# A change to a kernel

A Trainium2 kernel in raw Bass. Each change is traced through the code before it is run; then its result is given, and at the end why.

## The inputs

From the reference program:

~~~python
kernel_name = 'mk_macaron_d1_jaxref_r4_c7fbf4'
~~~

The reference program's inputs, by name, type and shape:

~~~text
L0_attn_hidden_states: float32 [8, 512, 256]
L0_attn_Wq: float32 [256, 256]
L0_attn_bq: float32 [256]
L0_attn_Wk: float32 [256, 256]
L0_attn_bk: float32 [256]
L0_attn_Wv: float32 [256, 256]
L0_attn_bv: float32 [256]
L0_ffn_gamma1: float32 [256]
L0_ffn_Wq: float32 [256, 256]
L0_ffn_bq: float32 [256]
L0_ffn_Wdown: float32 [256, 64]
L0_ffn_bdown: float32 [64]
L0_ffn_Wup: float32 [64, 512]
L0_ffn_bup: float32 [512]
L0_ffn_Wo: float32 [256, 256]
L0_ffn_bo: float32 [256]
L0_ffn_gamma2: float32 [256]
L0_ffn_Wg: float32 [256, 8]
L0_ffn_bg: float32 [8]
L0_ffn_We: float32 [8, 256, 256]
~~~

## The kernel

This version passes the check below. Parts that the changes do not touch are left out, as marked.

~~~python
from contextlib import ExitStack
import concourse.bass as bass
from concourse import mybir
F32 = mybir.dt.float32
F32R = mybir.dt.float32r
ALU = mybir.AluOpType
ACT = mybir.ActivationFunctionType
AX = mybir.AxisListType
P = 128
# ... lines 10 to 115 stand in the diff
    units = 2 * NT * B
    opening = [("stats",), ("rstd",)] + [("xs", i) for i in range(NT)]
    front = [("hT", 0), ("hT", 1), ("qk", 0), ("qk", 1), ("qk", 2), ("qk", 3), ("v", 0), ("v", 1)]
# ... lines 119 to 156 left out
class Chain:
    def __init__(self, sem):
        self.sem, self.n = sem, 0
    def step(self, ins):
        self.n += 1
        ins.then_inc(self.sem, 1)
def macaron(nc, a, out):
    x_dram = a["L0_attn_hidden_states"]
    B, S, D = x_dram.shape
    NT = S // P
    KC = D // P
    L = a["L0_ffn_Wdown"].shape[1]
    E = a["L0_ffn_We"].shape[0]
    H, HD = 16, D // 16
    G = 8
    GD = D // G
    T4 = P // HD // 2
    NR = 32
    HALF = P // 2
    WIN = 3 * H
# ... lines 177 to 180 left out
    with ctx:
        def sem(name):
            return ctx.enter_context(nc.semaphore(name))
        def sbt(scope, name, shape, dt=F32):
            return scope.enter_context(nc.sbuf_tensor(name, shape, dt))
        psum = ctx.enter_context(nc.psum_tensor("psum", [P, 8, BANK], F32))
# ... lines 187 to 194 left out
        wo = sbt(ctx, "wo", [P, 2, KC, D], F32R)
# ... lines 196 to 198 left out
        we = sbt(ctx, "we", [P, 2, KC, E, D], F32R)
# ... lines 200 to 209 left out
        l_we = [sem(f"l_we{k}") for k in range(KC)]
# ... lines 211 to 215 left out
        (s_hT, s_hT_hi, s_hT_lo, s_down, s_la_hi, s_la_lo) = (
            sem(n) for n in ("s_hT", "s_hT_hi", "s_hT_lo", "s_down", "s_la_hi", "s_la_lo"))
        s_q, s_q_turned, s_kv, s_kv_turned = (sem(n) for n in ("s_q", "s_q_turned", "s_kv", "s_kv_turned"))
        s_kvx = {w: sem("s_kvx" + w) for w in "VPA"}
        (s_score, s_sub, s_exp, s_rc, s_pT, s_at, s_attend, s_on) = (
            sem(n) for n in ("s_score", "s_sub", "s_exp", "s_rc", "s_pT", "s_at", "s_attend", "s_on"))
        s_onT, s_ot = sem("s_onT"), sem("s_ot")
        (s_oT, s_oT_hi, s_oT_lo, s_x1p, s_wo, s_x1, s_sq, s_ms, s_rms2, s_xh, s_xs2) = (
            sem(n) for n in ("s_oT", "s_oT_hi", "s_oT_lo", "s_x1p", "s_wo", "s_x1", "s_sq", "s_ms", "s_rms2", "s_xh", "s_xs2"))
        (s_h2T, s_h2_hi, s_h2_lo, s_gl, s_gT, s_gTT, s_gsub, s_gexp, s_gate) = (
            sem(n) for n in ("s_h2T", "s_h2_hi", "s_h2_lo", "s_gl", "s_gT", "s_gTT", "s_gsub", "s_gexp", "s_gate"))
        s_em, s_ev, s_y, s_xi = (sem(n) for n in ("s_em", "s_ev", "s_y", "s_xi"))
# ... lines 228 to 237 left out
        def open_with_bias(e, bank, at, times):
            lo, n = at
            e.matmul(psum[:, bank, 0:times * n].rearrange("p (t n) -> p t n", t=times), ones2[:, :],
                     bias[:, lo:lo + n].unsqueeze(1).to_broadcast([P, times, n]), start=True, stop=False, skip_group_check=True)
        def three(hl, i, w):
            cols = slice(i * P, (i + 1) * P)
            return [(hl[:, x, k, cols], w[:, y, k]) for k in range(KC) for x, y in THREE]
# ... lines 245 to 251 stand in the diff
                raw = sb("bn_raw", [P, NT, 6])
                mv = [sb(f"mv{n}", [P, NT, 2]) for n in range(4)]
                rs = [sb(f"rs{n}", [P, 4, NT]) for n in range(4)]
                xs = sb("xs", [P, NT, D])
                hT = sb("hT", [P, 2, KC, S], F32R)
# ... lines 257 to 260 left out
                ex = [sb(f"ex{n}", [P, BANK]) for n in range(2)]
                mx = [sb(f"mx{n}", [P, NR]) for n in range(2)]
                sm = [sb(f"sm{n}", [P, NR]) for n in range(2)]
                rc = [sb(f"rc{n}", [P, NR]) for n in range(3)]
                at = [sb(f"at{n}", [P, NR // 2, WIN]) for n in range(2)]
                on = sb("on", [P, BANK])
                ot = [sb(f"ot{n}", [P, 2, D]) for n in range(2)]
                oT = sb("oT", [P, 2, KC, S], F32R)
                x1 = sb("x1", [P, NT, D])
                xs2 = sb("xs2", [P, NT, D])
# ... lines 271 to 276 left out
                gate = [sb(f"gate{n}", [P, NT, E]) for n in range(2)]
                y = sb("y", [P, 4, D])
                negm = [sb(f"negm{n}", [P, 2, NT]) for n in range(4)]
                we_raw = [kvx[1][:, k * NR // KC:(k + 1) * NR // KC].rearrange("p r w t d -> p (r w t d)").rearrange(
# ... lines 281 to 293 left out
                def freed_by(piece):
                    name, n = piece[0], piece[1]
                    k, job = 2 * (k0 + n), k0 + n + 1
                    c = 2 * k0 + n + 1
                    if name == "hT":
                        return s_hT_lo, k + piece[2] + 1
                    if name == "down":
                        return s_la_lo, job
                    if name == "q":
                        return s_q_turned, k + piece[2] + 1
                    if name == "kv":
                        return s_kv_turned, k + piece[2] + 1
                    if name == "scores":
                        return s_sub, c
                    if name == "turn_probs":
                        return s_at, c
                    if name == "attend":
                        return s_on, c
                    if name == "turn_out":
                        return s_ot, c
                    if name == "oT":
                        return s_oT_lo, k + piece[2] + 1
                    if name == "wo":
                        return s_x1, k + piece[2] + 1
                    if name == "h2T":
                        return s_h2_lo, k + piece[2] + 1
# ... lines 320 to 331 stand in the diff
                            for j in range(4):
                                pi = 4 * a4 + j
                                for u in range(2):
                                    rows = slice(u * HALF, (u + 1) * HALF)
                                    ins = e.matmul(psum[32 * j:32 * j + 32, 3 + u, a4 * HALF:(a4 + 1) * HALF],
                                                   left[rows, pi, half * H:half * H + 2 * H], right[rows, 2 * pi + half, w, :, :],
# ... lines 338 to 344 stand in the diff
                            e.wait_ge(*before[piece])
                        b = bank_of.get(piece)
                        if name == "hT":
                            kk = piece[2]
# ... lines 349 to 354 left out
                        elif name == "down":
                            if k == 0:
                                e.wait_ge(s_lo, 1)
                            e.wait_ge(s_hT_lo, 2 * k + 2)
                            terms = [(wd[:, y_, kk, :], hT[:, x_, kk, :]) for kk in range(KC) for x_, y_ in THREE]
                            product(e, psum[:, b, :], terms).then_inc(s_down, 1)
                        elif name == "q":
                            p = piece[2]
                            if k == 0 and p == 0:
                                e.wait_ge(s_consts_dve, 3)
                                e.wait_ge(s_lo, 3)
                            open_with_bias(e, b, BQ, 2)
                            for i in (2 * p, 2 * p + 1):
                                ins = product(e, psum[:, b, (i % 2) * D:(i % 2 + 1) * D], three(hT, i, wq), True)
                            ins.then_inc(s_q, 1)
                        elif name == "kv":
# ... lines 371 to 378 left out
                            ins.then_inc(s_kv, 1)
                        elif name == "scores":
                            c, cg = s, 2 * k0 + s
                            if c == 0:
                                e.wait_ge(s_pad, 5 * (phase + 1))
                            for w in "VPA":
                                e.wait_ge(s_kvx[w], cg + 1)
                            windows(e, qc[c % 3], kvx[c % 2], 0).then_inc(s_score, 1)
                        elif name == "turn_probs":
                            c, cg = s, 2 * k0 + s
# ... lines 389 to 392 left out
                        elif name == "attend":
                            c, cg = s, 2 * k0 + s
                            e.wait_ge(s_at, cg + 1)
                            windows(e, at[c % 2], kvx[c % 2], 1).then_inc(s_attend, 1)
                        elif name == "turn_out":
                            c, cg = s, 2 * k0 + s
# ... lines 399 to 402 left out
                        elif name == "oT":
                            kk = piece[2]
# ... lines 405 to 419 left out
                        elif name == "h2T":
                            kk = piece[2]
# ... lines 422 to 436 left out
                        elif name == "expert":
# ... lines 438 to 448 left out
                            product(e, psum[:, u % 3, :], three(h2[s % 2], i, we[:, :, :, 2 * n:2 * n + 2, :])).then_inc(s_em, 1)
# ... lines 450 to 453 left out
                def dve_program(e):
                    own = dve_own
                    def split_lo(dst_lo, src, dst_hi, load, count, hi):
                        e.wait_ge(load, count)
                        e.wait_ge(s_hi, hi)
                        e.tensor_tensor(dst_lo, src, dst_hi.bitcast(F32), ALU.subtract).then_inc(s_lo, 1)
                    if phase == 0:
                        e.wait_ge(s_const, 1)
                        own.step(e.tensor_reduce(mask8[:, :], ident[:, :].rearrange("p (t c) -> p t c", c=HD), AX.X, ALU.add))
                        e.wait_ge(own.sem, own.n)
                        e.tensor_tensor(mask4[:, :], mask8[:, 0:T4], mask8[:, T4:], ALU.add).then_inc(s_consts_dve, 1)
# ... lines 465 to 471 stand in the diff
                        m, r, nm = mv[s % 4], rs[s % 4], negm[s % 4]
                        if name == "stats":
                            if phase == 0:
                                e.wait_ge(l_x[s], 16)
                            else:
# ... lines 477 to 482 stand in the diff
                            e.wait_ge(own.sem, own.n)
                            for i in range(NT):
                                ins = e.bn_aggr(m[:, i, :], raw[:, i, :])
                            own.step(ins)
                            e.wait_ge(own.sem, own.n)
                            e.tensor_scalar(r[:, 3, :], m[:, :, 1], LN_EPS, None, ALU.add).then_inc(s_stat, 1)
                        elif name == "rms1":
# ... lines 490 to 494 left out
                            e.tensor_scalar(r[:, 3, :], r[:, 3, :], RMS_EPS, None, ALU.add).then_inc(s_var2, 1)
                        elif name == "scaled":
                            e.wait_ge(s_rms1, k + 1)
                            own.step(e.tensor_tensor(r[:, 2, :], r[:, 1, :], r[:, 0, :], ALU.mult))
                            e.wait_ge(own.sem, own.n)
                            own.step(e.scalar_tensor_tensor(out=nm[:, 0, :], in0=m[:, :, 0], scalar=-1.0, in1=r[:, 2, :],
                                                            op0=ALU.mult, op1=ALU.mult))
# ... lines 502 to 535 stand in the diff
                                e.wait_ge(s_score, 2 * k + p - 2)
                            e.wait_ge(s_q, 2 * k + p + 1)
# ... lines 538 to 544 stand in the diff
                                for w in "VPA":
                                    e.wait_ge(s_kvx[w], 2 * k + p - 2)
                            e.wait_ge(s_kv, 2 * k + p + 1)
                            kv = psum[:, 3:5, :].rearrange("p b (g w d) -> p w b g d", w=2, d=HD)
                            e.transpose(kvc[n][:, :, 0, :].rearrange("p r h -> p h r"),
# ... lines 550 to 578 stand in the diff
                                e.wait_ge(s_onT, cg)
                            e.wait_ge(s_rc, cg + 1)
                            e.wait_ge(s_attend, cg + 1)
                            for u in range(2):
# ... lines 583 to 589 stand in the diff
                            e.wait_ge(s_onT, cg + 1)
# ... lines 591 to 630 stand in the diff
                            e.wait_ge(own.sem, own.n)
                            own.step(e.reciprocal(gs[:, 2, :], gs[:, 1, :]))
                            e.wait_ge(own.sem, own.n)
# ... lines 634 to 643 stand in the diff
                            e.wait_ge(s_em, 16 * k0 + u + 1)
                            for w in range(2):
                                if n or w:
                                    e.wait_ge(s_ev, done + w)
                                else:
                                    e.wait_ge(s_xh, k + 1)
                                e.scalar_tensor_tensor(out=xi, in0=psum[:, u % 3, w * D:(w + 1) * D],
                                                       scalar=gate[s % 2][:, i, 2 * n + w:2 * n + w + 1], in1=xi,
                                                       op0=ALU.mult, op1=ALU.add).then_inc(s_ev, 1)
                def expand(e, c, who, emit):
                    cg = 2 * k0 + c
# ... lines 655 to 659 left out
                    else:
                        e.wait_ge(s_attend, cg - 1)
                    e.wait_ge(s_q_turned, cg + 1)
                    e.wait_ge(s_kv_turned, cg + 1)
# ... lines 664 to 669 left out
                def act_program(e):
                    own = act_own
                    def split_hi(dst, src, load, count):
                        e.wait_ge(load, count)
# ... lines 674 to 716 stand in the diff
                            e.wait_ge(s_pT, cg + 1)
# ... lines 718 to 730 stand in the diff
                            e.wait_ge(s_x1, 2 * k + p + 1)
                            for i in (2 * p, 2 * p + 1):
                                ins = e.activation(xs2[:, i, :], x1[:, i, :], ACT.Square, accum_out=ssq[s % 2][:, i:i + 1])
                            ins.then_inc(s_sq, 1)
                        elif name == "xs2":
                            e.wait_ge(s_rms2, k + 1)
# ... lines 737 to 764 stand in the diff
                                e.wait_ge(s_xi, 4 * k + i)
                            e.wait_ge(s_gate, k + 1)
                            e.wait_ge(s_em, 16 * k0 + u + 1)
                            for w in range(2):
                                e.activation(y[:, n // 2 * 2 + w, :], psum[:, u % 3, w * D:(w + 1) * D], ACT.Copy,
                                             scale=gate[s % 2][:, i, 2 * n + w:2 * n + w + 1]).then_inc(s_y, 1)
                def pool_program(e):
# ... lines 772 to 781 left out
                    for q in qc:
# ... lines 783 to 789 stand in the diff
                        if name == "rstd":
                            if k == 0:
# ... lines 792 to 801 stand in the diff
                            for i in range(NT):
# ... lines 803 to 811 stand in the diff
                            e.wait_ge(s_rs, k + 1)
                            for i in range(NT):
# ... lines 814 to 820 stand in the diff
                            i = piece[2]
                            xi = X[:, s, i, :]
                            e.wait_ge(s_y, 16 * k + 4 * i + 4)
                            own.step(e.tensor_tensor(y[:, 0:2, :], y[:, 0:2, :], y[:, 2:4, :], ALU.add))
                            e.wait_ge(own.sem, own.n)
                            own.step(e.tensor_tensor(y[:, 0, :], y[:, 0, :], y[:, 1, :], ALU.add))
                            e.wait_ge(s_ev, 16 * k + 4 * i + 4)
                            e.wait_ge(own.sem, own.n)
                            e.tensor_tensor(xi, xi, y[:, 0, :], ALU.add).then_inc(s_xi, 1)
# ... lines 830 to 866 left out
                with nc.Block() as block:
                    @block.tensor
                    def _(e):
# ... lines 870 to 882 left out
        def attention():
            NQ = S // 2
            HH = G // 2
            EXR = 3
# ... lines 887 to 895 left out
                xs = sb("xs", [P, NT, D])
                hT = sb("hT", [P, 2, KC, S], F32R)
# ... lines 898 to 906 left out
                def freed_by(piece):
                    name, n = piece[0], piece[1]
                    if name == "hT":
                        return a_hT_lo, 2 * n + piece[2] + 1
                    if name == "qk":
                        return a_part, 4 * n + piece[2] + 1
                    return a_v, 2 * n + piece[2] + 1
# ... lines 914 to 1184 left out
~~~

## The check

Each version is built for the chip and then run in the instruction-level simulator with its race detector on. The run must end, and the outputs must be finite and agree with the reference within bounds. A version can fail by a data race, a semaphore race, a deadlock, NaN or inf, wrong values, a read of memory that it has not written, or a refusal by the build. The simulator fills memory that was never written with NaN and refuses most reads of bytes that still belong to an earlier tile.

## Change 1, to the kernel above

~~~diff
--- before.py
+++ after.py
@@ -10,106 +10,147 @@
 BANK = 512
 LN_EPS = 1e-5
 RMS_EPS = 1e-6
-W_BACK, W_TOK, W_FRONT = 10, 10, 11
 EXPAND = "VPAAVPAV"
 THREE = ((0, 0), (1, 0), (0, 1))
-def interleave(*lists):
-    live = [[g, n, 0] for g, n in lists if g is not None]
-    while live:
-        live.sort(key=lambda x: x[2] / x[1])
-        g = live[0]
-        g[2] += 1
-        try:
-            next(g[0])
-        except StopIteration:
-            live.pop(0)
-def ffn_plan(B, NT, KC, with_weights):
-    plan = []
-    put = lambda *piece: plan.append(piece)
-    def norm(s):
-        put("stats", s)
-        yield
-        put("rstd", s)
-        yield
-        put("rms1", s)
-        yield
-        put("scaled", s)
-    def front(s):
+RING = {"hT": ("hT_hi", "hT_lo"), "down": ("la_hi", "la_lo"), "q": ("q_turn",), "turn_probs": ("at",), "turn_out": ("out_turn",),
+        "oT": ("oT_hi", "oT_lo"), "wo": ("x1",), "h2T": ("h2_hi", "h2_lo"), "gate": ("gate_copy",), "gateT": ("gate_sub",)}
+WIDE = {"kv": ("kv_turn",), "scores": ("top",), "attend": ("mult",)}
+def ffn_steps(B, NT, KC, with_weights):
+    steps = {}
+    def put(engine, ns, step, *after):
+        steps[step] = (engine, ns, after)
+    if with_weights:
+        for n, (later, act, dve) in enumerate(((9, 450, 450), (2, 650, 720), (3, 1500, 3000), (1, 650, 720),
+                                                 (3, 650, 720), (1, 250, 250), (10, 2000, 2300), (5, 2000, 2300))):
+            put("SP", 1000 * later, ("load", n))
+            put("ACT", act, ("split_hi", n), ("load", n))
+            put("DVE", dve, ("split_lo", n), ("split_hi", n))
+    for s in range(B):
+        put("DVE", 1950, ("stats", s), ("x1_base", s - 4))
+        put("POOL", 1030, ("rstd", s), ("stats", s))
+        put("DVE", 550, ("rms1", s), ("rstd", s))
+        put("POOL", 1030, ("rms1_pow", s), ("rms1", s))
+        put("DVE", 500, ("scaled", s), ("rms1_pow", s))
+        put("POOL", 2200, ("xs", s), ("scaled", s), ("hT", s - 1, KC - 1))
         for k in range(KC):
-            put("hT", s, k)
-            yield
-        put("down", s)
-        yield
+            put("PE", 440, ("hT", s, k), ("xs", s), ("down", s - 1), ("q", s - 1, 1))
+            put("ACT", 680, ("hT_hi", s, k), ("hT", s, k))
+            put("DVE", 720, ("hT_lo", s, k), ("hT_hi", s, k))
+        put("PE", 1400, ("down", s), ("hT_lo", s, KC - 1), ("kv", s - 1, 1), ("split_lo", 0))
+        put("ACT", 690, ("la_hi", s), ("down", s))
+        put("DVE", 760, ("la_lo", s), ("la_hi", s))
         for p in range(NT // 2):
-            put("q", s, p)
-            yield
-            put("kv", s, p)
-            yield
-        if s + 1 < B:
-            yield from norm(s + 1)
-    def tokens(s):
-        for c in range(2 * s, 2 * s + 2 if s < B else 2 * s + 1):
-            if c == 0:
-                put("expand", 0)
-            if c < 2 * B:
-                put("scores", c)
-                if c == 0 and with_weights:
-                    put("split_experts")
-                yield
-            if c:
-                put("turn_probs", c - 1)
-                yield
-                put("attend", c - 1)
-            yield
-            if c + 1 < 2 * B:
-                put("expand", c + 1)
-            yield
-            if c:
-                put("turn_out", c - 1)
-            yield
-    def back(s):
-        while ("turn_out", 2 * s + 1) not in plan:
-            yield
+            c = 2 * s + p
+            put("PE", 1650, ("q", s, p), ("hT_lo", s, KC - 1), ("scores", c - 3), ("split_lo", 2))
+            put("DVE", 1160, ("q_turn", s, p), ("q", s, p))
+            put("PE", 1400, ("kv", s, p), ("la_lo", s), *((f"expand_{w}", c - 3) for w in "VPA"), ("split_lo", 3))
+            put("DVE", 2200, ("kv_turn", s, p), ("kv", s, p))
+            for w, engine, ns in (("V", "DVE", 1900), ("P", "POOL", 1450), ("A", "ACT", 2150)):
+                put(engine, ns, (f"expand_{w}", c), ("q_turn", s, p), ("kv_turn", s, p), ("attend", c - 2),
+                    ("split_lo", 7 if c else 5))
+            put("PE", 1450, ("scores", c), *((f"expand_{w}", c) for w in "VPA"), ("turn_probs", c - 2), ("total", c - 2))
+            put("DVE", 1450, ("top", c), ("scores", c))
+            put("ACT", 630, ("exp", c), ("top", c))
+            put("DVE", 1050, ("total", c), ("exp", c))
+            put("PE", 440, ("turn_probs", c), ("exp", c), ("attend", c - 2))
+            put("ACT", 690, ("at", c), ("turn_probs", c))
+            put("PE", 1450, ("attend", c), ("at", c), ("turn_out", c - 1))
+            put("DVE", 800, ("mult", c), ("attend", c), ("total", c))
+            put("PE", 440, ("turn_out", c), ("mult", c), ("oT", s - 1, KC - 1))
+            put("DVE", 710, ("out_turn", c), ("turn_out", c))
         for k in range(KC):
-            put("oT", s, k)
-        put("x1", s)
-        yield
+            put("PE", 440, ("oT", s, k), ("out_turn", 2 * s + 1), ("wo", s - 1, 1))
+            put("ACT", 600, ("oT_hi", s, k), ("oT", s, k))
+            put("DVE", 680, ("oT_lo", s, k), ("oT_hi", s, k))
+        put("POOL", 2300, ("x1_base", s), ("scaled", s), ("half", s - 1), ("xs2", s - 1))
         for p in range(NT // 2):
-            put("wo", s, p)
-            yield
-        put("half", s)
-        yield
-        put("xs2", s)
-        yield
+            put("PE", 1650, ("wo", s, p), ("oT_lo", s, KC - 1), ("x1_base", s), ("split_lo", 4))
+            put("DVE", 680, ("x1", s, p), ("wo", s, p))
+            put("ACT", 1200, ("square", s, p), ("x1", s, p), ("h2T", s - 1, KC - 1))
+        put("DVE", 300, ("mean", s), ("square", s, 1))
+        put("POOL", 1030, ("rms2", s), ("mean", s))
+        put("DVE", 1210, ("half", s), ("x1", s, 1))
+        put("ACT", 2000, ("xs2", s), ("rms2", s))
         for k in range(KC):
-            put("h2T", s, k)
-            yield
-        put("gate", s)
-        yield
-        put("gateT", s)
-        yield
-        put("gate_softmax", s)
-        yield
-    def experts(s):
+            put("PE", 440, ("h2T", s, k), ("xs2", s), ("expert", s - 2, NT - 1, 3), ("gate", s - 2))
+            put("ACT", 690, ("h2_hi", s, k), ("h2T", s, k))
+            put("DVE", 750, ("h2_lo", s, k), ("h2_hi", s, k))
+        put("PE", 1400, ("gate", s), ("h2_lo", s, KC - 1), ("gateT", s - 1))
+        put("ACT", 680, ("gate_copy", s), ("gate", s))
+        put("PE", 300, ("gateT", s), ("gate_copy", s), ("gate_soft", s - 1))
+        put("DVE", 400, ("gate_sub", s), ("gateT", s))
+        put("ACT", 230, ("gate_exp", s), ("gate_sub", s))
+        put("DVE", 750, ("gate_soft", s), ("gate_exp", s))
         for i in range(NT):
             for n in range(4):
-                put("expert", s, i, n)
-                yield
-            put("ysum", s, i)
-    for _ in norm(0):
-        pass
-    if with_weights:
-        put("weights_early")
-    for step in range(B + 3):
-        interleave(
-            (tokens(step - 1), W_TOK) if 0 <= step - 1 <= B else (None, 1),
-            (front(step), W_FRONT) if step < B else (None, 1),
-            (experts(step - 3), 4 * NT) if 0 <= step - 3 else (None, 1),
-            (back(step - 2), W_BACK) if 0 <= step - 2 < B else (None, 1),
-        )
-        if step == 0 and with_weights:
-            put("weights_late")
-    return plan
+                u = 16 * s + 4 * i + n - 3
+                last = ("add", "y")[u % 2], u // 16, u // 4 % 4, u % 4
+                put("PE", 1400, ("expert", s, i, n), ("h2_lo", s, KC - 1), last, ("split_lo", 7))
+                if n % 2 == 0:
+                    put("DVE", 950, ("add", s, i, n), ("expert", s, i, n), ("gate_soft", s), ("half", s))
+                else:
+                    put("ACT", 950, ("y", s, i, n), ("expert", s, i, n), ("gate_soft", s), ("ysum", s, i - 1) if i else
+                        ("ysum", s - 1, NT - 1))
+            put("POOL", 2800, ("ysum", s, i), ("y", s, i, 3), ("add", s, i, 2))
+    return steps
+def ffn_orders(steps, hop=150):
+    follow, left, last = {p: [] for p in steps}, {}, {}
+    for p, (engine, ns, after) in steps.items():
+        earlier = [q for q in (*after, last.get(p[0])) if q in steps]
+        last[p[0]] = p
+        left[p] = len(earlier)
+        for q in earlier:
+            follow[q].append(p)
+    todo, line = dict(left), [p for p in steps if not left[p]]
+    for p in line:
+        for q in follow[p]:
+            todo[q] -= 1
+            if not todo[q]:
+                line.append(q)
+    assert len(line) == len(steps)
+    rank = {}
+    for p in reversed(line):
+        rank[p] = steps[p][1] + max((rank[q] + hop for q in follow[p]), default=0)
+    engines = ("PE", "DVE", "ACT", "POOL", "SP")
+    free = dict.fromkeys(engines, 0)
+    ready = {n: {} for n in engines}
+    orders = {n: [] for n in engines}
+    holder = {5: None, 6: None, 7: None, 3: None}
+    bank_of, before, end, came = {}, {}, {}, {}
+    never = 1 << 40
+    for p in steps:
+        if not left[p]:
+            ready[steps[p][0]][p] = 0
+    def empty(bank):
+        p = holder[bank]
+        return 0 if p is None else end.get(((RING | WIDE)[p[0]][-1], *p[1:]), never)
+    def possible(p):
+        start = ready[steps[p][0]][p]
+        if p[0] in RING:
+            start = max(start, min(empty(b) for b in (5, 6, 7)) + hop)
+        elif p[0] in WIDE:
+            start = max(start, empty(3) + hop)
+        return max(start, free[steps[p][0]])
+    while len(end) < len(steps):
+        now, engine = min((min((possible(p) for p in ready[n]), default=never), n) for n in engines)
+        assert now < never
+        p = max((q for q in ready[engine] if possible(q) <= now), key=lambda q: rank[q])
+        del ready[engine][p]
+        orders[engine].append(p)
+        if p[0] in RING or p[0] in WIDE:
+            bank = min((5, 6, 7), key=empty) if p[0] in RING else 3
+            bank_of |= {(name, *p[1:]): bank for name in (p[0], *(RING | WIDE)[p[0]])}
+            before[p], holder[bank] = holder[bank], p
+        start = now
+        end[p] = now + steps[p][1]
+        if engine != "SP":
+            free[engine] = end[p]
+        for q in follow[p]:
+            left[q] -= 1
+            came[q] = max(came.get(q, 0), end[p] + (hop if steps[q][0] != engine else 0))
+            if not left[q]:
+                ready[steps[q][0]][q] = came[q]
+    return orders, bank_of, before, end
 def attention_plan(B, NT, KC):
     plan = []
     put = lambda *piece: plan.append(piece)
@@ -245,7 +286,7 @@
         def ffn(tag):
             phase = 0 if tag == "a" else 1
             k0 = phase * B
-            plan = ffn_plan(B, NT, KC, phase == 0)
+            orders, bank_of, held, _ = ffn_orders(ffn_steps(B, NT, KC, phase == 0))
             with ExitStack() as scope:
                 def sb(name, shape, dt=F32):
                     return sbt(scope, f"{name}{tag}", shape, dt)
@@ -320,12 +361,7 @@
                     if name == "gate":
                         return s_gT, job
                     return s_gsub, job
-                ring = [p for p in plan if p[0] in ("hT", "down", "q", "turn_probs", "turn_out", "oT", "wo", "h2T",
-                                                    "gate", "gateT")]
-                bank_of = {p: 5 + (n + 1) % 3 for n, p in enumerate(ring)}
-                before = {p: freed_by(ring[n - 3]) for n, p in enumerate(ring) if n >= 3}
-                wide = [p for p in plan if p[0] in ("kv", "scores", "attend")]
-                before |= {p: freed_by(wide[n - 1]) for n, p in enumerate(wide) if n >= 1}
+                before = {p: freed_by(q) for p, q in held.items() if q}
                 def windows(e, left, right, w):
                     for a4 in range(4):
                         for half in range(2):
@@ -338,7 +374,7 @@
                                                    start=(half == 0), stop=(half == 1), skip_group_check=True)
                     return ins
                 def pe_program(e):
-                    for piece in plan:
+                    for piece in orders["PE"]:
                         name, s = piece[0], piece[1] if len(piece) > 1 else 0
                         k = k0 + s
                         if piece in before:
@@ -465,7 +501,7 @@
                         e.tensor_copy(row1[:, :], ident[0:2, 1:2]).then_inc(s_consts_dve, 1)
                         e.wait_ge(s_const, 3)
                         e.tensor_copy(ones2[0:2, :], ones2f).then_inc(s_consts_dve, 1)
-                    for piece in plan:
+                    for piece in orders["DVE"]:
                         name, s = piece[0], piece[1] if len(piece) > 1 else 0
                         k = k0 + s
                         b = bank_of.get(piece)
@@ -477,6 +513,8 @@
                                 e.wait_ge(a_add, 2 * s + 2)
                             if k:
                                 e.wait_ge(s_stat, k)
+                            if s >= 4:
+                                e.wait_ge(s_x1p, k - 3)
                             for i in range(NT):
                                 ins = e.bn_stats(raw[:, i, :], X[:, s, i, :])
                             own.step(ins)
@@ -502,34 +540,38 @@
                             e.wait_ge(own.sem, own.n)
                             e.scalar_tensor_tensor(out=nm[:, 1, :], in0=m[:, :, 0], scalar=-1.0, in1=r[:, 0, :],
                                                    op0=ALU.mult, op1=ALU.mult).then_inc(s_rs, 1)
-                        elif name == "weights_early":
+                        elif piece == ("split_lo", 0):
                             split_lo(wd[:, 1], raw_d.rearrange("p k r l -> p k (r l)"), wd[:, 0], l_wd, 32, 1)
+                        elif piece == ("split_lo", 1):
                             split_lo(wq[:, 1], raw_q, wq[:, 0], l_wq, 16, 2)
+                        elif piece == ("split_lo", 2):
                             e.wait_ge(s_hi, 3)
                             e.wait_ge(s_consts_dve, 2)
                             own.step(e.tensor_scalar(bhi.bitcast(F32R), bhi, row1[:, 0:1], None, ALU.mult))
                             e.wait_ge(own.sem, own.n)
                             e.wait_ge(s_const, 4)
                             e.tensor_tensor(bias[0:2, :], raw_b, bhi, ALU.subtract).then_inc(s_lo, 1)
+                        elif piece == ("split_lo", 3):
                             split_lo(wu[:, 1], raw_u, wu[:, 0], l_wu, 32, 4)
-                        elif name == "weights_late":
+                        elif piece == ("split_lo", 4):
                             split_lo(wo[:, 1], raw_o, wo[:, 0], l_wo, 16, 5)
+                        elif piece == ("split_lo", 5):
                             split_lo(wg[:, 1], raw_g, wg[:, 0], l_wg, 16, 6)
-                        elif name == "split_experts":
-                            for kk in range(KC):
-                                split_lo(we[:, 1, kk], we_raw[kk], we[:, 0, kk], l_we[kk], 16, 7 + kk)
-                        elif name == "hT":
+                        elif name == "split_lo":
+                            kk = s - 6
+                            split_lo(we[:, 1, kk], we_raw[kk], we[:, 0, kk], l_we[kk], 16, 7 + kk)
+                        elif name == "hT_lo":
                             kk = piece[2]
                             e.wait_ge(s_hT_hi, 2 * k + kk + 1)
                             e.scalar_tensor_tensor(out=hT[:, 1, kk, :], in0=psum[:, b, :], scalar=gam[:, 0, kk:kk + 1],
                                                    in1=hT[:, 0, kk, :].bitcast(F32), op0=ALU.mult,
                                                    op1=ALU.subtract).then_inc(s_hT_lo, 1)
-                        elif name == "down":
+                        elif name == "la_lo":
                             up = slice(L, 2 * L)
                             e.wait_ge(s_la_hi, k + 1)
                             e.scalar_tensor_tensor(out=la[up, :], in0=psum[up, b, :], scalar=bdn[up, 0:1],
                                                    in1=la[up, :].bitcast(F32), op0=ALU.add, op1=ALU.subtract).then_inc(s_la_lo, 1)
-                        elif name == "q":
+                        elif name == "q_turn":
                             p = piece[2]
                             n = (2 * s + p) % 3
                             if 2 * s + p >= 3:
@@ -538,7 +580,7 @@
                             src = psum[:, b, :].rearrange("p (b h d) -> p h b d", b=2, h=H)
                             wide_q = qc[n][:, :, :].rearrange("p r (e h) -> p h r e", h=H)
                             e.transpose(wide_q[:, :, :, 0:3:2], src).then_inc(s_q_turned, 1)
-                        elif name == "kv":
+                        elif name == "kv_turn":
                             p = piece[2]
                             n = (2 * s + p) % 3
                             if 2 * s + p >= 3:
@@ -550,29 +592,35 @@
                                         kv[:, 0].rearrange("p b g d -> p g b d"))
                             e.transpose(kvc[n][:, :, 1, :].rearrange("p r h -> p h r"),
                                         kv[:, 1].rearrange("p b g d -> p d b g")).then_inc(s_kv_turned, 1)
-                        elif name == "expand":
+                        elif name == "expand_V":
                             expand(e, s, "V", lambda o, src, m_: e.tensor_scalar(o, src, m_, None, ALU.mult))
-                        elif name == "scores":
+                        elif name == "top":
                             c, cg = s, 2 * k0 + s
-                            e_, m_, s_, r_ = ex[c % 2], mx[c % 2], sm[c % 2], rc[c % 3]
+                            e_, m_ = ex[c % 2], mx[c % 2]
                             ps = psum[:, 3:5, 0:BANK // 2].rearrange("p u (t g) -> p u t g", g=H)
                             mu = m_[:, :].rearrange("p (u t) -> p u t", u=2)
                             e.wait_ge(s_score, cg + 1)
                             own.step(e.tensor_reduce(mu, ps, AX.X, ALU.max))
                             if c >= 2:
                                 e.wait_ge(s_pT, cg - 1)
+                                e.wait_ge(s_rc, cg - 1)
                             e.wait_ge(own.sem, own.n)
                             for u in range(2):
                                 ins = e.tensor_tensor(by_half(e_)[:, :, u], by_group(u),
                                                       mu[:, u].rearrange("p (a t) -> p a t", a=4).unsqueeze(3).to_broadcast(
                                                           [P, 4, T4, H]), ALU.subtract)
                             ins.then_inc(s_sub, 1)
+                        elif name == "total":
+                            c, cg = s, 2 * k0 + s
+                            e_, s_, r_ = ex[c % 2], sm[c % 2], rc[c % 3]
+                            if c >= 3:
+                                e.wait_ge(s_on, cg - 2)
                             e.wait_ge(s_exp, cg + 1)
                             own.step(e.tensor_reduce(s_[:, :], e_[:, :].rearrange("p (t g) -> p t g", g=H), AX.X, ALU.add))
                             e.wait_ge(own.sem, own.n)
                             e.reciprocal(r_[:, :].rearrange("p (u a t) -> p a u t", u=2, a=4),
                                          s_[:, :].rearrange("p (a u t) -> p a u t", u=2, a=4)).then_inc(s_rc, 1)
-                        elif name == "attend":
+                        elif name == "mult":
                             c, cg = s, 2 * k0 + s
                             ru = rc[c % 3][:, :].rearrange("p (u a t) -> p u a t", u=2, a=4)
                             if c:
@@ -583,7 +631,7 @@
                                 ins = e.tensor_tensor(by_half(on)[:, :, u], by_group(u),
                                                       ru[:, u].unsqueeze(3).to_broadcast([P, 4, T4, HD]), ALU.mult)
                             ins.then_inc(s_on, 1)
-                        elif name == "turn_out":
+                        elif name == "out_turn":
                             c, cg = s, 2 * k0 + s
                             if c >= 2:
                                 e.wait_ge(s_oT, 2 * (cg // 2 - 1) + 2)
@@ -591,40 +639,43 @@
                             src = psum[:, b, :].rearrange("p (r h) -> p h r", h=H)
                             dst = ot[c % 2][:, :, :].rearrange("p b (h d) -> p h b d", h=H)
                             e.transpose(dst, src).then_inc(s_ot, 1)
-                        elif name == "oT":
+                        elif name == "oT_lo":
                             kk = piece[2]
                             e.wait_ge(s_oT_hi, 2 * k + kk + 1)
                             e.tensor_tensor(oT[:, 1, kk, :], psum[:, b, :], oT[:, 0, kk, :].bitcast(F32),
                                             ALU.subtract).then_inc(s_oT_lo, 1)
-                        elif name == "wo":
+                        elif name == "x1":
                             p = piece[2]
                             v = x1[:, 2 * p:2 * p + 2, :].rearrange("p i d -> p (i d)")
                             e.wait_ge(s_x1p, k + 1)
                             e.wait_ge(s_wo, 2 * k + p + 1)
                             e.tensor_tensor(v, psum[:, b, :], v, ALU.add).then_inc(s_x1, 1)
-                        elif name == "half":
+                        elif name == "mean":
                             q = rms[s % 2]
                             e.wait_ge(s_sq, 2 * k + 2)
                             e.tensor_scalar(q[:, :], ssq[s % 2][:, :], 1.0 / D, RMS_EPS, ALU.mult, ALU.add).then_inc(s_ms, 1)
+                        elif name == "half":
                             xv = X[:, s].rearrange("p i d -> p (i d)")
                             e.wait_ge(s_x1, 2 * k + 2)
                             e.scalar_tensor_tensor(out=xv, in0=x1[:, :, :].rearrange("p i d -> p (i d)"), scalar=0.5,
                                                    in1=xv, op0=ALU.mult, op1=ALU.add).then_inc(s_xh, 1)
-                        elif name == "h2T":
+                        elif name == "h2_lo":
                             kk = piece[2]
                             h = h2[s % 2]
                             e.wait_ge(s_h2_hi, 2 * k + kk + 1)
                             e.scalar_tensor_tensor(out=h[:, 1, kk, :], in0=psum[:, b, :], scalar=gam[:, 1, kk:kk + 1],
                                                    in1=h[:, 0, kk, :].bitcast(F32), op0=ALU.mult,
                                                    op1=ALU.subtract).then_inc(s_h2_lo, 1)
-                        elif name == "gateT":
+                        elif name == "gate_sub":
                             pg = psum[:, b, 0:NT * E].rearrange("p (i e) -> p i e", e=E)
+                            if k:
+                                e.wait_ge(s_gate, k)
                             e.wait_ge(s_gTT, k + 1)
                             own.step(e.tensor_reduce(gs[:, 0, :], pg, AX.X, ALU.max))
                             e.wait_ge(own.sem, own.n)
                             e.tensor_tensor(gl[:, :, :], pg, gs[:, 0, :].unsqueeze(2).to_broadcast([P, NT, E]),
                                             ALU.subtract).then_inc(s_gsub, 1)
-                        elif name == "gate_softmax":
+                        elif name == "gate_soft":
                             g = gate[s % 2]
                             e.wait_ge(s_gexp, k + 1)
                             own.step(e.tensor_reduce(gs[:, 1, :], gl[:, :, :], AX.X, ALU.add))
@@ -634,10 +685,11 @@
                             own.step(e.tensor_scalar(gs[:, 0, :], gs[:, 2, :], 0.5, None, ALU.mult))
                             if s >= 2:
                                 e.wait_ge(s_y, 16 * (k - 1))
+                                e.wait_ge(s_ev, 16 * (k - 1))
                             e.wait_ge(own.sem, own.n)
                             e.tensor_tensor(g[:, :, :], gl[:, :, :], gs[:, 0, :].unsqueeze(2).to_broadcast([P, NT, E]),
                                             ALU.mult).then_inc(s_gate, 1)
-                        elif name == "expert" and piece[3] % 2 == 0:
+                        elif name == "add":
                             i, n = piece[2], piece[3]
                             u, xi, done = 16 * s + 4 * i + n, X[:, s, i, :], 16 * k + 4 * i + n
                             e.wait_ge(s_gate, k + 1)
@@ -674,43 +726,47 @@
                         e.activation(dst, src, ACT.Copy).then_inc(s_hi, 1)
                     if phase == 0:
                         e.preload_act_table_set("natural_log_exp_and_others")
-                    for piece in plan:
+                    for piece in orders["ACT"]:
                         name, s = piece[0], piece[1] if len(piece) > 1 else 0
                         k = k0 + s
                         b = bank_of.get(piece)
-                        if name == "weights_early":
+                        if piece == ("split_hi", 0):
                             split_hi(wd[:, 0], raw_d.rearrange("p k r l -> p k (r l)"), l_wd, 32)
+                        elif piece == ("split_hi", 1):
                             split_hi(wq[:, 0], raw_q, l_wq, 16)
+                        elif piece == ("split_hi", 2):
                             split_hi(bhi.bitcast(F32R), raw_b, l_bias, 128)
+                        elif piece == ("split_hi", 3):
                             split_hi(wu[:, 0], raw_u, l_wu, 32)
-                        elif name == "weights_late":
+                        elif piece == ("split_hi", 4):
                             split_hi(wo[:, 0], raw_o, l_wo, 16)
+                        elif piece == ("split_hi", 5):
                             split_hi(wg[:, 0], raw_g, l_wg, 16)
-                        elif name == "split_experts":
-                            for kk in range(KC):
-                                split_hi(we[:, 0, kk], we_raw[kk], l_we[kk], 16)
-                        elif name == "hT":
+                        elif name == "split_hi":
+                            split_hi(we[:, 0, s - 6], we_raw[s - 6], l_we[s - 6], 16)
+                        elif name == "hT_hi":
                             kk = piece[2]
                             if k == 0 and kk == 0:
                                 e.wait_ge(l_gam1, 16)
                             if s:
-                                e.wait_ge(s_kv, 2 * k)
+                                e.wait_ge(s_down, k)
+                                e.wait_ge(s_q, 2 * k)
                             e.wait_ge(s_hT, 2 * k + kk + 1)
                             e.activation(hT[:, 0, kk, :], psum[:, b, :], ACT.Copy, scale=gam[:, 0, kk:kk + 1]).then_inc(s_hT_hi, 1)
-                        elif name == "down":
+                        elif name == "la_hi":
                             if k == 0:
                                 e.wait_ge(l_bdn, 32)
                             if s:
                                 e.wait_ge(s_kv, 2 * k)
                             e.wait_ge(s_down, k + 1)
                             e.activation(la[:, :], psum[:, b, :], ACT.Identity, bias=bdn[:, 0:1]).then_inc(s_la_hi, 1)
-                        elif name == "expand":
+                        elif name == "expand_A":
                             expand(e, s, "A", lambda o, src, m_: e.activation(o, src, ACT.Copy, scale=m_))
-                        elif name == "scores":
+                        elif name == "exp":
                             c, cg = s, 2 * k0 + s
                             e.wait_ge(s_sub, cg + 1)
                             e.activation(ex[c % 2][:, :], ex[c % 2][:, :], ACT.Exp, scale=float(HD) ** -0.5).then_inc(s_exp, 1)
-                        elif name == "turn_probs":
+                        elif name == "at":
                             c, cg = s, 2 * k0 + s
                             if c >= 2:
                                 e.wait_ge(s_attend, cg - 1)
@@ -718,13 +774,13 @@
                             src = psum[:, b, :].rearrange("p (r e h) -> p r e h", e=2, h=H)
                             dst = at[c % 2][:, :, :].rearrange("p r (e h) -> p r e h", h=H)[:, :, 0:3:2, :]
                             e.activation(dst, src, ACT.Copy).then_inc(s_at, 1)
-                        elif name == "oT":
+                        elif name == "oT_hi":
                             kk = piece[2]
                             if s:
                                 e.wait_ge(s_wo, 2 * k)
                             e.wait_ge(s_oT, 2 * k + kk + 1)
                             e.activation(oT[:, 0, kk, :], psum[:, b, :], ACT.Copy).then_inc(s_oT_hi, 1)
-                        elif name == "wo":
+                        elif name == "square":
                             p = piece[2]
                             if s:
                                 e.wait_ge(s_h2T, 2 * k)
@@ -737,28 +793,29 @@
                             for i in range(NT):
                                 ins = e.activation(xs2[:, i, :], x1[:, i, :], ACT.Copy, scale=rms[s % 2][:, i:i + 1])
                             ins.then_inc(s_xs2, 1)
-                        elif name == "h2T":
+                        elif name == "h2_hi":
                             kk = piece[2]
                             if k == 0 and kk == 0:
                                 e.wait_ge(l_gam2, 16)
                             if s >= 2:
+                                e.wait_ge(s_gl, k - 1)
                                 e.wait_ge(s_em, 16 * (k - 1))
                             elif phase == 0:
                                 e.wait_ge(s_lo, 3)
                             e.wait_ge(s_h2T, 2 * k + kk + 1)
                             e.activation(h2[s % 2][:, 0, kk, :], psum[:, b, :], ACT.Copy,
                                          scale=gam[:, 1, kk:kk + 1]).then_inc(s_h2_hi, 1)
-                        elif name == "gate":
+                        elif name == "gate_copy":
                             if k == 0:
                                 e.wait_ge(l_bgate, 16)
                             if s:
                                 e.wait_ge(s_gTT, k)
                             e.wait_ge(s_gl, k + 1)
                             e.activation(gT[:, :], psum[0:E, b, :], ACT.Identity, bias=bgate[:, 0:1]).then_inc(s_gT, 1)
-                        elif name == "gate_softmax":
+                        elif name == "gate_exp":
                             e.wait_ge(s_gsub, k + 1)
                             e.activation(gl[:, :, :], gl[:, :, :], ACT.Exp).then_inc(s_gexp, 1)
-                        elif name == "expert" and piece[3] % 2 == 1:
+                        elif name == "y":
                             i, n = piece[2], piece[3]
                             u = 16 * s + 4 * i + n
                             if 4 * s + i:
@@ -783,7 +840,7 @@
                         e.memset(q[:, :, H:2 * H], 0.0).then_inc(s_pad, 1)
                     for q in at:
                         e.memset(q[:, :, H:2 * H], 0.0).then_inc(s_pad, 1)
-                    for piece in plan:
+                    for piece in orders["POOL"]:
                         name, s = piece[0], piece[1] if len(piece) > 1 else 0
                         k = k0 + s
                         r, nm = rs[s % 4], negm[s % 4]
@@ -792,10 +849,10 @@
                                 e.wait_ge(own.sem, own.n)
                             e.wait_ge(s_stat, k + 1)
                             e.tensor_tensor(r[:, 0, :], r[:, 3, :], half_neg[:, 0:NT], ALU.pow).then_inc(s_rstd, 1)
-                        elif name == "rms1":
+                        elif name == "rms1_pow":
                             e.wait_ge(s_var2, k + 1)
                             e.tensor_tensor(r[:, 1, :], r[:, 3, :], half_neg[:, 0:NT], ALU.pow).then_inc(s_rms1, 1)
-                        elif name == "scaled":
+                        elif name == "xs":
                             if s:
                                 e.wait_ge(s_hT, 2 * k)
                             e.wait_ge(s_rs, k + 1)
@@ -803,9 +860,9 @@
                                 ins = e.tensor_scalar(xs[:, i, :], X[:, s, i, :], r[:, 2, i:i + 1], nm[:, 0, i:i + 1],
                                                       ALU.mult, ALU.add)
                             ins.then_inc(s_xs, 1)
-                        elif name == "expand":
+                        elif name == "expand_P":
                             expand(e, s, "P", lambda o, src, m_: e.tensor_scalar(o, src, m_, 1.0, ALU.mult, ALU.mult))
-                        elif name == "x1":
+                        elif name == "x1_base":
                             if s:
                                 e.wait_ge(s_xh, k)
                                 e.wait_ge(s_xs2, k)
@@ -814,7 +871,7 @@
                                 ins = e.tensor_scalar(x1[:, i, :], X[:, s, i, :], r[:, 0, i:i + 1], nm[:, 1, i:i + 1],
                                                       ALU.mult, ALU.add)
                             ins.then_inc(s_x1p, 1)
-                        elif name == "half":
+                        elif name == "rms2":
                             e.wait_ge(s_ms, k + 1)
                             e.tensor_tensor(rms[s % 2][:, :], rms[s % 2][:, :], half_neg[:, 0:NT], ALU.pow).then_inc(s_rms2, 1)
                         elif name == "ysum":
~~~

### Trace

1. The hunks in order.
 - Top: `interleave` and `ffn_plan` become `ffn_steps`, a dependency table, and `ffn_orders`, a list scheduler giving one order per engine, `bank_of` for banks 3, 5, 6, 7, and `before`.
 - `ffn`: `orders, bank_of, held`; `before = {p: freed_by(q) ...}`.
 - PE loop follows `orders["PE"]`.
 - DVE: pieces renamed and split (`top`/`total`, `mean`/`half`, `split_lo` 0..7). New waits: `s_x1p` in stats, `s_rc` in top, `s_on` in total, `s_gate` in gate_sub, `s_ev` in gate_soft.
 - ACT: pieces renamed; `hT_hi` waits `s_down, k` and `s_q, 2*k` instead of `s_kv, 2*k`; `h2_hi` gains `s_gl, k-1`.
 - POOL: renames only. No buffer or shape changes.

2. Do counters still mean the n-th piece? `earlier = [... last.get(p[0])]` chains every piece to the previous piece of its name, so `s_hT`, `s_q`, `s_em`, `s_y`, `s_ev`, `s_lo` rise in the old sequence. For `split_lo`, piece n raises `s_lo` to n+1, matching thresholds 1 (down) and 3 (q). Names sharing one semaphore do not exist across engines: `s_hi` is raised by ACT and `s_lo` by DVE. Each wait keeps its meaning.

3. Bank allocation. First ring piece: `holder` is None for all, so bank 5, no `before`. A later piece takes `min((5,6,7), key=empty)` and gets `before[p] = holder[bank]`. `possible` admits it only when that holder's last reader has ended. `freed_by` names that reader's semaphore: `hT` `s_hT_lo`, `down` `s_la_lo`, `gate` `s_gT`, `wo` `s_x1`. Bank 3 stands for 3 and 4; scores are freed by `s_sub`, raised after `top` read both banks; attend by `s_on`. Keys such as `("x1", s, p)` equal the DVE pieces, so `b` is found. Expert banks `u % 3` are disjoint. No collision here.

4. Can a ring or wide holder wait on PE for release? `kv_turn` waits `s_kvx` for expand(c-3), listed under `kv` itself. `top(c)` waits `s_pT, cg-1` and `s_rc, cg-1`, both listed under `scores`. `mult` needs `total(c)`, reached from `exp(c)` without PE. `x1` waits `s_x1p`, listed under `wo`. Releases need nothing further from PE.

5. New `hT_hi` waits. hT(s-1) is read by `down(s-1)` and by q(s-1,0), q(s-1,1); `kv` reads `la`. `s_down >= k` is k0+s finished downs; `s_q >= 2k` is both q pieces. For k0=0, s=1: 1 and 2. `la_hi` still waits `s_kv, 2*k`. Complete.

6. Softmax buffers. `ex[c%2]` is rewritten by `top(c)`; its readers are turn_probs(c-2) and total(c-2), both now waited for. `rc[c%3]` is rewritten by `total(c)`; reader mult(c-3) is covered by `s_on >= cg-2` (c=3: 1). Is mult(c-3) earlier on DVE? total(c) follows scores(c), expand(c), attend(c-2), turn_out(c-3), mult(c-3). Yes. `mx` and `sm` are rewritten after c-2 has passed through `exp` and `s_rc`.

7. Statistics slots `s%4`. stats(4) waits `s_x1p >= k-3`, i.e. x1_base(0) done. xs(0) also reads `r` and `nm`; is it before x1_base(0) on POOL? For s=0 both become ready on `scaled`, and xs has the far longer rank. For s>0, x1_base(s) needs half(s-1), which descends from hT(s-1), while xs(s) needs only that hT. xs therefore leads, and x1_base's own `s_rs` wait covers `nm[:,1]`.

8. X, x1, xs2. `half` writes X after `s_x1`; the POOL readers of X came before `s_x1p`. `add` with n=w=0 waits `s_xh, k+1`, so splitting `mean` from `half` is safe. x1_base(s) waits `s_xh` and `s_xs2`; xs2(s-1) descends from both squares by `s_sq`, `s_ms`, `s_rms2`. `square` waits `s_h2T, 2*k` before touching xs2. `rms[s%2]` is rewritten by mean(s), whose `s_sq` comes from ACT after xs2(s-2).

9. h2 and gate. `h2[s%2]` readers: gate(s-2) covered by `s_gl >= k-1`, experts by `s_em >= 16(k-1)`. `gl` and `gs` are covered by `s_gate >= k`; gateT(s) lists gate_soft(s-1), so the wait precedes no later DVE piece. `gate[s%2]` readers are `y` and `add`, each 16 increments per s, and both are waited for.

10. Is every code wait in the table? Of the waits on other scheduled pieces, one is not: gate_soft(s) waits for add(s-2,3,2) and y(s-2,3,3). If DVE placed gate_soft(s) before that add, DVE would hang. h2T(s) lists expert(s-2,3,3), and expert(s-2,3,2) ends before that. The add is ready 150 later, while gate_soft(s) is several microseconds away through h2_hi, h2_lo, gate, gate_copy, gateT, gate_sub, gate_exp. The add leads to expert(s-1,0,1), then through all remaining experts of s-1 and s, so its rank exceeds gate_soft(s)'s. Whenever both are ready the add is picked. The add is first.

11. For y(s-2,3,3) the engine is ACT. It waits for ysum(s-2,2) as well. Expert u=14 lists y u=11, so two expert times, 2800, pass before h2T(s) can start, plus over 5000 before gate_soft(s). The rank of y is likewise higher than that of gate_exp(s). A cycle would need ACT to place y behind a piece that depends on DVE work after gate_soft(s); POOL contention alone would have to delay ysum by that much. This is unlikely but not closed by a line.

12. Expert accumulation: y slots by `n // 2 * 2 + w`: n=1 gives 0,1; n=3 gives 2,3. ysum waits 16k+4i+4 on both `s_y` and `s_ev`. The guard `u = 16*s+4*i+n-3` at s=0 gives s=-1, absent from `steps` and filtered.

13. Raw weights: `we_raw` lies in `kvx[1]`, and expand(1) must follow `split_lo` 7. The table says so, but the POOL and ACT waits inside `expand` (lines 655 to 659) are left out, as are the other raw overlaps. Those waits are unchanged code and semaphore based for POOL, which the old order could not protect either. Unresolved uses of `plan` or `interleave` elsewhere cannot be read.

14. The buffers lost to reordering have each gained a wait (steps 5, 6, 7, 9), and counts agree. The riskiest new access is the rewrite of `gate[s%2]`, closed by `e.wait_ge(s_ev, 16 * (k - 1))` together with `s_y`; the matching deadlock question is answered by rank for the adds, with a small residue for y. The forecast is a pass, with deadlock the leading alternative.

Verdict before the run: it passes the check (chance of passing: 75 in 100).

### Result

The version failed with a data race.

~~~text
RaceCondition: Single-core race (core 0)
READ(hTb) without proper synchronization with prior op WRITE(hTb) which is Activation instruction #741, but this READ is only synchronized with Activation instructions through #740.
Prior Instruction I-17445 : ACT Activation wait:S[s_hT]>=22 out=[dt.float32r@hTb_set+512:[[2048, 128], [1, 512]]] in=[dt.float32@psum_set+3584:[[4096, 128], [1, 512]], 0, dt.float32@gam_set+1:[[4, 128], [1, 1]], 0] func=ActivationFunctionType.Copy  update:S[s_hT_hi]++1
Current Instruction I-11928 :  PE Matmult out=[dt.float32@psum_set+3072:[[4096, 128], [1, 256]]] in=[dt.float32r@wq_set+256:[[1024, 128], [1, 256]], dt.float32r@hTb_set+512:[[2048, 128], [1, 128]]] start_tensor_calc=False stop_tensor_calc=False tile_size=(128, 128) tile_position=(0, 0) 
~~~

## Trying a fix

The PE Matmult reads `hTb` at 512, chunk 1 of the high half, with `wq` at 256: the first `q` product. Activation #741 is its writer; `s_hT>=22` is `2 * k + kk + 1` with k=10, kk=1. PE is synchronized only through #740. The `q` branch has no wait on `s_hT_lo`; only `down` has it. The old plan put `down` first. In `ffn_steps` both merely follow `hT_lo`, so `for piece in orders["PE"]` can issue `q` first. The repair must order all four hT parts before every `q`; the wait belongs in `q`, leaving the scheduler free. Likewise `expert` may now precede `gate`, while no printed expert line waits for `h2_lo`; whether the left-out lines do is unknown, so it gets its own wait.

~~~diff
--- before.py
+++ after.py
@@ -400,4 +400,5 @@
                                 e.wait_ge(s_consts_dve, 3)
                                 e.wait_ge(s_lo, 3)
+                            e.wait_ge(s_hT_lo, 2 * k + 2)
                             open_with_bias(e, b, BQ, 2)
                             for i in (2 * p, 2 * p + 1):
@@ -483,4 +484,5 @@
                                 else:
                                     e.wait_ge(s_y, 4 * (ug // 4) + (ug % 4) // 2 * 2 + 2)
+                            e.wait_ge(s_h2_lo, 2 * k + 2)
                             product(e, psum[:, u % 3, :], three(h2[s % 2], i, we[:, :, :, 2 * n:2 * n + 2, :])).then_inc(s_em, 1)
                 def by_half(t):
~~~

Each `hT_lo` waits for its `hT_hi`, so `s_hT_lo >= 2 * k + 2` covers both chunks and both halves before `q`. The `expert` wait does the same for h2. Both producers are already listed in `ffn_steps` as predecessors, so neither wait adds a cycle, and no count or space changes. The remaining risk is a later hazard hidden by this stop, likely in a left-out PE branch that leaned on the old piece order. Chance of passing: 77 in 100.

The patched version passed the check.

The run confirms that the wait in `q` ends the reported race without a deadlock; the patched version was not run on a chip. It cures the fault and keeps the scheduler's orders and banks. The cause's "only `down` has it" holds for printed lines only, since lines 371 to 378 are left out. The `expert` wait guesses at left-out lines 438 to 448. No run tested it alone, and it may be redundant, but `three(h2[s % 2], ...)` needs that order anyway.

## Why change 1 failed

A table edge in `ffn_steps` orders issue in `ffn_orders` and emits no semaphore wait, so each branch that reads another engine's data needs its own wait, or one certain to precede it on that engine. Before the change, `front` put `down` of the same sequence ahead of `q`, and its wait covered both.

The rule comes from the message and the code. The Trainium skill's overview says that engines synchronize only through semaphores, so a chip could multiply stale `hT` (not run).

The trace in hindsight. Step 10 fell short. It asked "Is every code wait in the table?" and never the converse, whether each piece that reads another engine's data still has a wait that covers the writer. Step 5 looked at `q` only as a reader that `hT_hi` must outwait; no step checked the write-before-read side of `three(hT, i, wq)`. Step 2's "Each wait keeps its meaning" holds for the counts it speaks of, but it leaves out that the wait in `down` had also served `q`. Step 14's "The buffers lost to reordering have each gained a wait" is false for the same reason.

The residue left in step 11 about `y` did not become a deadlock: the patched version has the same table and orders, and it ran to the end. The waits before rewrites that steps 5, 6 and 9 found complete are unchanged in it as well.

To carry over. When a fixed issue order is replaced by a scheduler over a dependency table, look at every cross-engine table edge whose consumer itself touches what the producer wrote or read. The consumer's own branch, or a point certain to precede it on that engine, must hold a wait that covers the producer, directly or through another wait, as `s_hT_lo` covers `hT_hi`. A wait inherited from an earlier piece is lost once the two can swap.
